# Decayed multi-head attention plus a top-two expert feed-forward layer

A Trainium2 kernel in raw Bass, and a series of changes to it. Each change is traced through the code, then its result is given.

The vector engine normalises `x_sb` in place, and the tensor engine projects queries, keys, values and router logits through PSUM banks 4 to 7 for each of four batches. A bound on the query and key norms sets `flag`, and each engine that takes part in attention branches on it. The fast branch takes scores per unit (one head and two key tiles), which the vector engine mends, the scalar engine exponentiates and the tensor engine multiplies with `v_sb`; the other branch runs a softmax with its maximum. Eight experts per batch then accumulate into `acc`, and a second normalisation, the output projection and the residual form `z`. Engines are ordered only by counting semaphores.

## The inputs

The reference program's inputs, by name, type and shape:

~~~text
L0_attn_x: float32 [4, 512, 128]
L0_attn_Wq: float32 [128, 128]
L0_attn_Wk: float32 [128, 128]
L0_attn_Wv: float32 [128, 128]
L0_attn_Wo: float32 [128, 128]
L0_attn_W_down_kv: float32 [128, 32]
L0_attn_W_up_k: float32 [32, 128]
L0_attn_W_up_v: float32 [32, 128]
L0_ffn_Wr: float32 [8, 128]
L0_ffn_br: float32 [8]
L0_ffn_W1: float32 [8, 512, 128]
L0_ffn_b1: float32 [8, 512]
L0_ffn_W2: float32 [8, 128, 512]
L0_ffn_b2: float32 [8, 128]
L0_ffn_ln_w: float32 [128]
L0_ffn_ln_b: float32 [128]
~~~

## The kernel

This version passes the check below.

~~~python
import concourse.bass as bass
from concourse import mybir
from contextlib import ExitStack
fp32 = mybir.dt.float32
bf16 = mybir.dt.bfloat16
i32 = mybir.dt.int32
ALU = mybir.AluOpType
ACT = mybir.ActivationFunctionType
AX = mybir.AxisListType
P = 128
B, S, D = 4, 512, 128
HEADS, HD = 16, 8
LATENT = 32
EXPERTS, F = 8, 512
QT = S // P
TILES = B * QT
PAIRS = B * HEADS
FC = F // P
CLAMP = 10000.0
SCALE = 1.0 / (float(D) ** 0.5 + 1e-8)
SLOTS = 2
SAFE = 64.0
GROUP = 4
GROUPS = PAIRS // GROUP
UNITS = 2 * PAIRS
QUADS = UNITS // GROUP
SCORE_SLOTS = 3
OUT_BANK, TURN_BANK = 6, 7
HALVES = ((0, 3), (1, 2))
PARTS = 3
PRODUCTS = [(0, 0), (0, 1), (1, 0), (0, 2), (2, 0), (1, 1)]
VW = HD + 1
def build(nc, x, wq, wk, wv, wo, w_down, w_up_k, w_up_v, w_router, b_router, w1, b1, w2, b2, ln_w, ln_b,
          decay, identity, fold, mend, head_ones, out):
    with ExitStack() as ctx:
        def sb(name, shape, dt=fp32):
            return ctx.enter_context(nc.sbuf_tensor(name, shape, dt))
        def sem(name):
            return ctx.enter_context(nc.semaphore(name))
        x_sb = sb("x_sb", [P, TILES, D])
        xn = x_sb
        xnT = sb("xnT", [D, TILES * P])
        wq_sb, wk_sb, wv_sb, wo_sb = (sb(n, [D, D]) for n in ("wq_sb", "wk_sb", "wv_sb", "wo_sb"))
        wq_cols = sb("wq_cols", [D, D])
        wdown_sb = sb("wdown_sb", [D, LATENT])
        wup_sb = sb("wup_sb", [LATENT, 2, D])
        wkvT_sb = sb("wkvT_sb", [D, D])
        wlatT_sb = sb("wlatT_sb", [LATENT, D])
        wrec_sb = sb("wrec_sb", [D, 2, D])
        wr_sb = sb("wr_sb", [EXPERTS, D])
        wrT_sb = sb("wrT_sb", [D, EXPERTS])
        rows_sb = sb("rows_sb", [1, EXPERTS + 2 * D])
        rows_bc = sb("rows_bc", [P, EXPERTS + 2 * D])
        ones_row = sb("ones_row", [1, P])
        b1_sb = sb("b1_sb", [EXPERTS * FC, P])
        b1T_sb = sb("b1T_sb", [P, EXPERTS * FC])
        b2_sb = sb("b2_sb", [EXPERTS, D])
        w_raw = sb("w_raw", [P, 2, EXPERTS * FC, P])
        w1_sb, w2_sb = w_raw[:, 0], w_raw[:, 1]
        probs_fast = w_raw[:].rearrange("p a b c -> p (a b c)").rearrange("p (q g n) -> p q g n", q=2, g=GROUP)
        w1T = sb("w1T", [D, EXPERTS * FC, P])
        w2T = sb("w2T", [P, EXPERTS * FC, D])
        ident = sb("ident", [P, P])
        stats = sb("stats", [P, TILES, 6])
        mv = sb("mv", [P, TILES, 2])
        std = sb("std", [P, TILES])
        rstd = sb("rstd", [P, TILES])
        newton = sb("newton", [P, 3, TILES])
        logits = sb("logits", [P, TILES, EXPERTS])
        rank = sb("rank", [P, TILES, EXPERTS])
        first = sb("first", [P, TILES, EXPERTS])
        second = sb("second", [P, TILES, EXPERTS])
        pick = sb("pick", [P, TILES, EXPERTS])
        top = sb("top", [P, 8, TILES])
        cw = sb("cw", [P, TILES, EXPERTS])
        qT_sb = sb("qT_sb", [D, TILES * P])
        kT_sb = sb("kT_sb", [D, TILES * P])
        v_sb = sb("v_sb", [P, TILES, HEADS, VW])
        attn = qT_sb[:].rearrange("p (t h d) -> p t h d", t=TILES, h=HEADS)
        fold_sb = sb("fold_sb", [P, 2, S])
        mend_sb = sb("mend_sb", [P, S])
        ones_f = sb("ones_f", [P, HEADS])
        ones_b = sb("ones_b", [P, HEADS], bf16)
        squares = sb("squares", [P, 2, S], bf16)
        square_sums = sb("square_sums", [P, 2 * B])
        finite = sb("finite", [P, 2 * B])
        all_finite = sb("all_finite", [P, 1])
        norm_max = sb("norm_max", [HEADS, B, 2])
        bound = sb("bound", [HEADS, B])
        bound_max = sb("bound_max", [HEADS, 1])
        verdict = sb("verdict", [1, 4])
        flag = sb("flag", [1, 1], i32)
        folded = sb("folded", [P, S])
        parts = sb("parts", [P, 2, PARTS, S], bf16)
        out_heads = sb("out_heads", [P, S])
        inv_fast = sb("inv_fast", [P, QT, GROUP, 1])
        stacked = sb("stacked", [P, 2, 2, HEADS, S], bf16)
        q_rows, k_rows = stacked[:, 0], stacked[:, 1]
        words = stacked[:].rearrange("p a b h s -> p (a b h s)").bitcast(fp32)
        spot = [0]
        def over(n, size, part=P):
            a = words[0:part, spot[0]:spot[0] + n * size].rearrange("p (n s) -> p n s", n=n)
            spot[0] += n * size
            return a
        decay_sb = over(QT, S)
        q_head, k_head = over(SLOTS, S, HD), over(SLOTS, S, HD)
        clipped, decayed, probs, probsT = (over(SLOTS, S) for _ in range(4))
        spot[0] = 0
        hidden = over(2 * FC, S).rearrange("p (a c) s -> p a c s", a=2)
        cwT = over(TILES, P, EXPERTS)
        x_again = over(TILES, D)
        z = over(TILES, D)
        row_max = sb("row_max", [P, SLOTS])
        neg_max = sb("neg_max", [P, SLOTS])
        row_sum = sb("row_sum", [P, SLOTS])
        inv_sum = sb("inv_sum", [P, SLOTS])
        acc = xn
        attnT = kT_sb[:].rearrange("p (t f) -> p t f", t=TILES)
        ps = ctx.enter_context(nc.psum_tensor("ps", [P, 8, 512], fp32))
        q_scr = nc.dram_tensor("q_scr", (PAIRS, HD, S), fp32, kind="Internal").ap()
        k_scr = nc.dram_tensor("k_scr", (PAIRS, HD, S), fp32, kind="Internal").ap()
        x_in = [sem(f"x_in{b}") for b in range(B)]
        small_in, w1_in, w2_in, decay_in = sem("small_in"), sem("w1_in"), sem("w2_in"), sem("decay_in")
        scratch_out, stored = sem("scratch_out"), sem("stored")
        head_in = [sem(f"head_in{u}") for u in range(SLOTS)]
        dve, gen_step = sem("dve_step"), sem("gen_step")
        ones_set, kv_sum, var_ready, std_ready, xn_ready = (
            sem(n) for n in ("ones_set", "kv_sum", "var_ready", "std_ready", "xn_ready"))
        prep_psum, prep_copied = sem("prep_psum"), sem("prep_copied")
        xnT_psum, xnT_ready = sem("xnT_psum"), sem("xnT_ready")
        wT_psum, wT_ready = sem("wT_psum"), sem("wT_ready")
        proj_psum, qk_ready, v_ready, logits_ready = (
            sem(n) for n in ("proj_psum", "qk_ready", "v_ready", "logits_ready"))
        gap_ready, gap_exp = sem("gap_ready"), sem("gap_exp")
        scores_ready, scores_read, max_ready, probs_ready = (
            sem(n) for n in ("scores_ready", "scores_read", "max_ready", "probs_ready"))
        probsT_psum, probsT_ready, attn_psum, attn_read = (
            sem(n) for n in ("probsT_psum", "probsT_ready", "attn_psum", "attn_read"))
        cw_ready, cwT_psum, cwT_ready, bias_psum, acc_ready = (
            sem(n) for n in ("cw_ready", "cwT_psum", "cwT_ready", "bias_psum", "acc_ready"))
        x_back = sem("x_back")
        const_in, zeroed, v_ones = sem("const_in"), sem("zeroed"), sem("v_ones")
        squares_ready, norms_psum, norms_read, checks_ready, checks_psum, flag_ready = (
            sem(n) for n in ("squares_ready", "norms_psum", "norms_read", "checks_ready", "checks_psum", "flag_ready"))
        parts_ready = sem("parts_ready")
        rows_in = [sem(f"rows_in{u}") for u in range(2)]
        pool_step = sem("pool_step")
        fast_scores, fast_fixed, fast_probs, fast_used, fast_out, fast_heads, fast_outT, fast_done = (
            sem(n) for n in ("fast_scores", "fast_fixed", "fast_probs", "fast_used", "fast_out", "fast_heads",
                             "fast_outT", "fast_done"))
        fast_step, after_step = sem("fast_step"), sem("after_step")
        hidden_psum, hidden_ready, y_psum, y_read = (
            sem(n) for n in ("hidden_psum", "hidden_ready", "y_psum", "y_read"))
        attnT_psum, attnT_ready, wo_psum, z_var, z_std, out_ready = (
            sem(n) for n in ("attnT_psum", "attnT_ready", "wo_psum", "z_var", "z_std", "out_ready"))
        w_groups = 2 * EXPERTS
        def head_rows(ap, b):
            return ap[:, b * S:(b + 1) * S]
        def split(eng, waiter, then, b, sides):
            waiter.wait_ge(const_in, 32)
            for side in sides:
                kept = (qT_sb, kT_sb)[side]
                buf = folded[:]
                waiter.wait_ge(qk_ready, 2 * b + side + 1)
                if b:
                    waiter.wait_ge(rows_in[(b - 1) % 2], len(PRODUCTS) * 2 * 16 * ((b - 1) // 2 + 1))
                then(eng.tensor_tensor(buf, kept[:, b * S:(b + 1) * S], fold_sb[:, side, :], ALU.mult))
                then(eng.tensor_copy(parts[:, side, 0, :], buf), parts_ready)
                then(eng.tensor_tensor(buf, buf, parts[:, side, 0, :], ALU.subtract))
                then(eng.tensor_copy(parts[:, side, 1, :], buf), parts_ready)
                then(eng.tensor_tensor(parts[:, side, 2, :], buf, parts[:, side, 1, :],
                                       ALU.subtract), parts_ready)
        block = ctx.enter_context(nc.Block())
        @block.gpsimd
        def _(pool):
            steps = [0]
            def then(ins, signal=None):
                if signal is None:
                    steps[0] += 1
                    ins.then_inc(pool_step, 1)
                    pool.wait_ge(pool_step, steps[0])
                else:
                    ins.then_inc(signal, 1)
                    done[0] += 1
                    pool.wait_ge(signal, done[0])
            done = [2 * PARTS]
            nc.gpsimd.memset(stacked[:], 0.0).then_inc(zeroed, 1)
            nc.gpsimd.memset(v_sb[:, :, :, HD:VW], 1.0).then_inc(v_ones, 1)
            pool.wait_ge(parts_ready, 2 * PARTS)
            split(nc.gpsimd, pool, then, 1, (0, 1))
            pool.wait_ge(flag_ready, 1)
            fast = pool.value_load(flag[0:1, 0:1], min_val=0, max_val=1)
            with pool.If(fast == 1):
                for b in range(2, B):
                    split(nc.gpsimd, pool, then, b, (0, 1))
        @block.sync
        def _(sp):
            for b in range(B):
                sp.dma_start(x_sb[:, b * QT:(b + 1) * QT, :],
                             x[b].rearrange("(t p) d -> p t d", p=P)).then_inc(x_in[b], 16)
            for dst, src in ((ident[:], identity), (wk_sb[:], wk), (wv_sb[:], wv), (wq_sb[:], wq),
                             (wdown_sb[:], w_down), (wup_sb[:, 0, :], w_up_k), (wup_sb[:, 1, :], w_up_v),
                             (wr_sb[:], w_router), (wo_sb[:], wo),
                             (b1_sb[:], b1.rearrange("e (c p) -> (e c) p", p=P)), (b2_sb[:], b2),
                             (rows_sb[0:1, 0:EXPERTS], b_router.rearrange("(a n) -> a n", a=1)),
                             (rows_sb[0:1, EXPERTS:EXPERTS + D], ln_w.rearrange("(a n) -> a n", a=1)),
                             (rows_sb[0:1, EXPERTS + D:], ln_b.rearrange("(a n) -> a n", a=1)), (ones_f[:], head_ones)):
                sp.dma_start(dst, src).then_inc(small_in, 16)
            sp.dma_start(fold_sb[:], fold).then_inc(const_in, 16)
            sp.dma_start(mend_sb[:], mend).then_inc(const_in, 16)
            sp.dma_start(w1_sb, w1.rearrange("e (c p) h -> p (e c) h", p=P)).then_inc(w1_in, 16)
            sp.dma_start(w2_sb.rearrange("p (e c) f -> p e (c f)", c=FC),
                         w2.rearrange("e h f -> h e f")).then_inc(w2_in, 16)
            sp.wait_ge(zeroed, 1)
            def stack_rows(b):
                for side in range(2):
                    for part in range(PARTS):
                        sp.wait_ge(parts_ready, (b * 2 + side) * PARTS + part + 1)
                        for n, product in enumerate(PRODUCTS):
                            if product[side] == part:
                                sp.dma_start(stacked[n * HD:(n + 1) * HD, side, b % 2, :, :],
                                             parts[:, side, part, :]).then_inc(rows_in[b % 2], 16)
            stack_rows(0)
            stack_rows(1)
            sp.wait_ge(flag_ready, 1)
            fast = sp.value_load(flag[0:1, 0:1], min_val=0, max_val=1)
            for b in range(2):
                sp.wait_ge(rows_in[b], len(PRODUCTS) * 2 * 16)
            with sp.If(fast == 1):
                for b in range(2, B):
                    sp.wait_ge(fast_scores, (b - 1) * UNITS // B)
                    stack_rows(b)
            with sp.Else():
                sp.wait_ge(qk_ready, 2 * B)
                sp.dma_start(decay_sb, decay.rearrange("(t p) k -> p t k", p=P)).then_inc(decay_in, 16)
                for sc, src in ((q_scr, qT_sb), (k_scr, kT_sb)):
                    for b in range(B):
                        sp.dma_start(sc[b * HEADS:(b + 1) * HEADS].rearrange("h d s -> d h s"),
                                     head_rows(src, b)).then_inc(scratch_out, 16)
                sp.wait_ge(scratch_out, 2 * B * 16)
                def load_head(pair, u):
                    sp.dma_start(q_head[:, u:u + 1, :], q_scr[bass.ds(pair, 1)].rearrange("a d s -> d a s")).then_inc(head_in[u], 16)
                    sp.dma_start(k_head[:, u:u + 1, :], k_scr[bass.ds(pair, 1)].rearrange("a d s -> d a s")).then_inc(head_in[u], 16)
                for u in range(SLOTS):
                    load_head(u, u)
                with sp.Fori(0, PAIRS // SLOTS - 1) as m:
                    n = m * SLOTS
                    for u in range(SLOTS):
                        sp.wait_ge(scores_ready, (n + (u + 1)) * QT)
                        load_head(n + (SLOTS + u), u)
            sp.wait_ge(cwT_psum, 1)
            for b in range(B):
                sp.dma_start(x_again[:, b * QT:(b + 1) * QT, :], x[b].rearrange("(t p) d -> p t d", p=P)).then_inc(x_back, 16)
            for t in range(TILES):
                sp.wait_ge(out_ready, t + 1)
                sp.dma_start(out[t // QT, (t % QT) * P:(t % QT + 1) * P, :], z[:, t, :]).then_inc(stored, 16)
            sp.wait_ge(stored, TILES * 16)
        @block.tensor
        def _(pe):
            pe.wait_ge(small_in, 15 * 16)
            pe.wait_ge(ones_set, 1)
            nc.tensor.transpose(ps[:, 0, 0:EXPERTS], wr_sb[:], ident[0:EXPERTS, 0:EXPERTS])
            nc.tensor.transpose(ps[:, 0, 8:40], b1_sb[:], ident[0:32, 0:32]).then_inc(prep_psum, 1)
            nc.tensor.matmul(ps[:, 1, 0:EXPERTS + 2 * D], ones_row[:], rows_sb[:], start=True, stop=True).then_inc(prep_psum, 1)
            pe.wait_ge(kv_sum, 1)
            nc.tensor.transpose(ps[:, 2, 0:D], wk_sb[:], ident[:]).then_inc(prep_psum, 1)
            pe.wait_ge(prep_copied, 3)
            nc.tensor.matmul(ps[0:LATENT, 3, 0:D], wdown_sb[:], wkvT_sb[:], start=True, stop=True).then_inc(prep_psum, 1)
            pe.wait_ge(prep_copied, 4)
            nc.tensor.matmul(ps[:, 5, 0:2 * D], wlatT_sb[:], wup_sb[:].rearrange("l a d -> l (a d)"),
                             start=True, stop=True).then_inc(prep_psum, 1)
            pe.wait_ge(prep_copied, 5)
            for b in range(B):
                pe.wait_ge(xn_ready, (b + 1) * QT)
                for t in range(QT):
                    last = nc.tensor.transpose(ps[:, b, t * P:(t + 1) * P], xn[:, b * QT + t, :], ident[:])
                last.then_inc(xnT_psum, 1)
            def norms(b):
                pe.wait_ge(squares_ready, 2 * (b + 1))
                if b:
                    pe.wait_ge(norms_read, b)
                for side in range(2):
                    last = nc.tensor.matmul(ps[0:HEADS, side, :], ones_b[:], squares[:, side, :], start=True, stop=True)
                last.then_inc(norms_psum, 1)
            for b in range(B):
                tok = slice(b * S, (b + 1) * S)
                pe.wait_ge(xnT_ready, b + 1)
                if b:
                    pe.wait_ge(qk_ready, 2 * b)
                    pe.wait_ge(v_ready, b)
                    pe.wait_ge(logits_ready, b)
                nc.tensor.matmul(ps[:, 4, :], wq_cols[:], xnT[:, tok], start=True, stop=True)
                nc.tensor.matmul(ps[:, 5, :], wrec_sb[:, 0, :], xnT[:, tok], start=True, stop=True)
                for t in range(QT):
                    tile = xnT[:, (b * QT + t) * P:(b * QT + t + 1) * P]
                    nc.tensor.matmul(ps[:, 6, t * D:(t + 1) * D], tile, wrec_sb[:, 1, :], start=True, stop=True)
                for t in range(QT):
                    tile = xnT[:, (b * QT + t) * P:(b * QT + t + 1) * P]
                    last = nc.tensor.matmul(ps[:, 7, t * EXPERTS:(t + 1) * EXPERTS], tile, wrT_sb[:], start=True, stop=True)
                last.then_inc(proj_psum, 1)
                if b:
                    norms(b - 1)
            norms(B - 1)
            pe.wait_ge(checks_ready, 1)
            nc.tensor.transpose(ps[0:1, 2, 0:P], all_finite[:], ident[:])
            nc.tensor.transpose(ps[0:1, 2, P:P + HEADS], bound_max[:], ident[0:HEADS, 0:HEADS]).then_inc(checks_psum, 1)
            for g in range(w_groups):
                src, loaded = (w1_sb, w1_in) if g < EXPERTS else (w2_sb, w2_in)
                pe.wait_ge(loaded, 16)
                if g == 0:
                    pe.wait_ge(norms_read, B)
                    pe.wait_ge(flag_ready, 1)
                if g >= 4:
                    pe.wait_ge(wT_ready, g - 3)
                for c in range(FC):
                    last = nc.tensor.transpose(ps[:, g % 4, c * P:(c + 1) * P],
                                               src[:, (g % EXPERTS) * FC + c, :], ident[:])
                last.then_inc(wT_psum, 1)
            pe.wait_ge(wT_ready, w_groups)
            pe.wait_ge(qk_ready, 2 * B)
            pe.wait_ge(v_ready, B)
            fast = pe.value_load(flag[0:1, 0:1], min_val=0, max_val=1)
            with pe.If(fast == 1):
                def scores(n):
                    group, half, g = n // (2 * GROUP), n // GROUP % 2, n % GROUP
                    b, h = divmod(group * GROUP + g, HEADS)
                    if n % (UNITS // B) == 0:
                        pe.wait_ge(rows_in[b % 2], (b // 2 + 1) * len(PRODUCTS) * 2 * 16)
                    if n >= SCORE_SLOTS:
                        pe.wait_ge(fast_probs, n - SCORE_SLOTS + 1)
                    for k in range(2):
                        keys = HALVES[half][k] * P
                        last = nc.tensor.matmul(ps[:, 2 * (n % SCORE_SLOTS) + k, :], k_rows[:, b % 2, h, keys:keys + P],
                                                q_rows[:, b % 2, h, :], start=True, stop=True)
                    last.then_inc(fast_scores, 1)
                def outputs(quad, k):
                    group, half = divmod(quad, 2)
                    tile = HALVES[half][k]
                    first_tile, last_tile = (half, k) == (0, 0), (half, k) == (1, 1)
                    if k == 0:
                        pe.wait_ge(fast_probs, (quad + 1) * GROUP)
                    if first_tile and group:
                        pe.wait_ge(fast_heads, group)
                    for g in range(GROUP):
                        b, h = divmod(group * GROUP + g, HEADS)
                        last = nc.tensor.matmul(ps[32 * g:32 * g + VW, OUT_BANK, :], v_sb[:, b * QT + tile, h, :],
                                                probs_fast[:, quad % 2, g, k * S:(k + 1) * S],
                                                start=first_tile, stop=last_tile)
                    if k == 1:
                        last.then_inc(fast_used, 1)
                def turn(group):
                    pe.wait_ge(fast_heads, group + 1)
                    if group:
                        pe.wait_ge(fast_done, group)
                    for t in range(QT):
                        last = nc.tensor.transpose(ps[:, TURN_BANK, t * P:(t + 1) * P], out_heads[:, t * P:(t + 1) * P], ident[:])
                    last.then_inc(fast_outT, 1)
                pe.wait_ge(v_ones, 1)
                for n in range(UNITS + 3 * GROUP):
                    if n < UNITS:
                        scores(n)
                    quad, at = divmod(n - GROUP - 2, GROUP)
                    if 0 <= quad < QUADS and at < 2:
                        outputs(quad, at)
                    group, at = divmod(n - 4 * GROUP, 2 * GROUP)
                    if group >= 0 and at == 0:
                        turn(group)
                pe.wait_ge(fast_done, GROUPS)
            with pe.Else():
                def scores(pair, u, t):
                    s = t % SLOTS
                    nc.tensor.matmul(ps[:, s, :], q_head[:, u, t * P:(t + 1) * P], k_head[:, u, :],
                                     start=True, stop=True).then_inc(scores_ready, 1)
                def transposes(s):
                    for k in range(QT):
                        last = nc.tensor.transpose(ps[:, 2 + s, k * P:(k + 1) * P], probs[:, s, k * P:(k + 1) * P], ident[:])
                    last.then_inc(probsT_psum, 1)
                def outputs(b, h, s):
                    for k in range(QT):
                        last = nc.tensor.matmul(ps[:, 4 + s, 0:HD], probsT[:, s, k * P:(k + 1) * P],
                                                v_sb[:, bass.ds(b * QT + k, 1), bass.ds(h, 1), 0:HD], start=(k == 0), stop=(k == QT - 1))
                    last.then_inc(attn_psum, 1)
                with pe.Fori(0, B) as b, pe.Fori(0, HEADS // SLOTS) as m:
                    n = b * HEADS + m * SLOTS
                    for u in range(SLOTS):
                        pe.wait_ge(head_in[u], (n * 16 + 32))
                        for t in range(QT):
                            s = t % SLOTS
                            step = (n + u) * QT + t
                            scores(n + u, u, t)
                            pe.wait_ge(probs_ready, step + 1)
                            transposes(s)
                            pe.wait_ge(probsT_ready, step + 1)
                            outputs(b, m * SLOTS + u, s)
                pe.wait_ge(attn_read, PAIRS * QT)
            pe.wait_ge(cw_ready, 1)
            for g in range(4):
                for t in range(4):
                    last = nc.tensor.transpose(ps[0:EXPERTS, g, t * P:(t + 1) * P], cw[:, g * 4 + t, :], ident[:])
            last.then_inc(cwT_psum, 1)
            pe.wait_ge(cwT_ready, 1)
            for g in range(4):
                for t in range(4):
                    last = nc.tensor.matmul(ps[:, g, t * D:(t + 1) * D], cwT[:, g * 4 + t, :], b2_sb[:], start=True, stop=True)
            last.then_inc(bias_psum, 1)
            pe.wait_ge(acc_ready, 1)
            with pe.Fori(0, B) as b:
                for e in range(EXPERTS):
                    for c in range(FC):
                        if e:
                            pe.wait_ge(hidden_ready, b * (EXPERTS * FC) + ((e - 1) * FC + c + 1))
                        nc.tensor.matmul(ps[:, c, :], w1T[:, e * FC + c, :], xnT[:, bass.ds(b * S, S)],
                                         start=True, stop=True).then_inc(hidden_psum, 1)
                    pe.wait_ge(hidden_ready, b * (EXPERTS * FC) + (e + 1) * FC)
                    if e:
                        pe.wait_ge(y_read, b * EXPERTS + e)
                    for c in range(FC):
                        for t in range(QT):
                            last = nc.tensor.matmul(ps[:, 4 + e % 2, t * D:(t + 1) * D],
                                                    hidden[:, e % 2, c, t * P:(t + 1) * P], w2T[:, e * FC + c, :],
                                                    start=(c == 0 and t == 0), stop=(c == FC - 1 and t == QT - 1),
                                                    skip_group_check=True)
                    last.then_inc(y_psum, 1)
            for b in range(B):
                for t in range(QT):
                    last = nc.tensor.transpose(ps[:, b, t * P:(t + 1) * P],
                                               attn[:, b * QT + t, :, :].rearrange("p h d -> p (h d)"), ident[:])
                last.then_inc(attnT_psum, 1)
            pe.wait_ge(y_read, B * EXPERTS)
            for b in range(B):
                pe.wait_ge(attnT_ready, b + 1)
                for t in range(QT):
                    last = nc.tensor.matmul(ps[:, 4 + b, t * D:(t + 1) * D], attnT[:, b * QT + t, :], wo_sb[:],
                                            start=True, stop=True)
                last.then_inc(wo_psum, 1)
        @block.scalar
        def _(act):
            act.wait_ge(var_ready, 1)
            nc.scalar.activation(std[:], newton[:, 0, :], ACT.Sqrt).then_inc(std_ready, 1)
            for b in range(B):
                act.wait_ge(xnT_psum, b + 1)
                nc.scalar.copy(xnT[:, b * S:(b + 1) * S], ps[:, b, :]).then_inc(xnT_ready, 1)
            for b in range(B):
                tok = slice(b * S, (b + 1) * S)
                act.wait_ge(proj_psum, b + 1)
                if b:
                    act.wait_ge(norms_psum, b)
                for side, (kept, scale) in enumerate(((qT_sb, SCALE), (kT_sb, 1.0))):
                    nc.scalar.activation(squares[:, side, :], ps[:, 4 + side, :], ACT.Square, scale=scale,
                                         accum_out=square_sums[:, 2 * b + side:2 * b + side + 1]).then_inc(squares_ready, 1)
                    nc.scalar.mul(kept[:, tok], ps[:, 4 + side, :], scale).then_inc(qk_ready, 1)
            for g in range(0, w_groups):
                dst = w1T if g < EXPERTS else w2T
                act.wait_ge(wT_psum, g + 1)
                nc.scalar.copy(dst[:, (g % EXPERTS) * FC:(g % EXPERTS + 1) * FC, :],
                               ps[:, g % 4, :].rearrange("p (c f) -> p c f", c=FC)).then_inc(wT_ready, 1)
            act.wait_ge(gap_ready, 1)
            nc.scalar.activation(top[:, 5, :], top[:, 4, :], ACT.Exp).then_inc(gap_exp, 1)
            act.wait_ge(flag_ready, 1)
            fast = act.value_load(flag[0:1, 0:1], min_val=0, max_val=1)
            with act.If(fast == 1):
                for n in range(UNITS):
                    quad, g = divmod(n, GROUP)
                    act.wait_ge(fast_fixed, n + 1)
                    if quad >= 2 and g == 0:
                        act.wait_ge(fast_used, quad - 1)
                    nc.scalar.activation(probs_fast[:, quad % 2, g, :].rearrange("p (k q) -> p k q", k=2),
                                         ps[:, 2 * (n % SCORE_SLOTS):2 * (n % SCORE_SLOTS) + 2, :], ACT.Exp).then_inc(fast_probs, 1)
            with act.Else():
                with act.Fori(0, PAIRS) as n:
                    for t in range(QT):
                        s = t % SLOTS
                        step = n * QT + t
                        act.wait_ge(max_ready, step + 1)
                        nc.scalar.activation(probs[:, s, :], decayed[:, s, :], ACT.Exp, bias=neg_max[:, s:s + 1],
                                             accum_out=row_sum[:, s:s + 1]).then_inc(probs_ready, 1)
                        act.wait_ge(probsT_psum, step + 1)
                        nc.scalar.copy(probsT[:, s, :], ps[:, 2 + s, :]).then_inc(probsT_ready, 1)
            with act.Fori(0, B) as b:
                for e in range(EXPERTS):
                    if e >= 2:
                        act.wait_ge(y_psum, b * EXPERTS + (e - 1))
                    for c in range(FC):
                        act.wait_ge(hidden_psum, b * (EXPERTS * FC) + (e * FC + c + 1))
                        nc.scalar.activation(hidden[:, e % 2, c, :], ps[:, c, :], ACT.Gelu,
                                             bias=b1T_sb[:, e * FC + c:e * FC + c + 1]).then_inc(hidden_ready, 1)
            for b in range(B):
                act.wait_ge(attnT_psum, b + 1)
                nc.scalar.copy(attnT[:, b * QT:(b + 1) * QT, :], ps[:, b, :].rearrange("p (t f) -> p t f", t=QT)).then_inc(attnT_ready, 1)
            act.wait_ge(z_var, 1)
            nc.scalar.activation(std[:], newton[:, 0, :], ACT.Sqrt).then_inc(z_std, 1)
        @block.vector
        def _(v):
            steps = [0]
            split_done = [0]
            def then(ins, signal=None):
                if signal is None:
                    steps[0] += 1
                    ins.then_inc(dve, 1)
                    v.wait_ge(dve, steps[0])
                else:
                    ins.then_inc(signal, 1)
                    split_done[0] += 1
                    v.wait_ge(signal, split_done[0])
            def refine_rstd(var, eps, waits, signal, done):
                then(nc.vector.tensor_scalar(newton[:, 0, :], var, eps, None, ALU.add))
                nc.vector.tensor_copy(newton[:, 1, :], newton[:, 0, :]).then_inc(signal, 1)
                v.wait_ge(done, 1)
                then(nc.vector.reciprocal(rstd[:], std[:]))
                then(nc.vector.tensor_tensor(newton[:, 2, :], rstd[:], rstd[:], ALU.mult))
                then(nc.vector.tensor_tensor(newton[:, 2, :], newton[:, 2, :], newton[:, 0, :], ALU.mult))
                then(nc.vector.tensor_scalar(newton[:, 2, :], newton[:, 2, :], -0.5, 1.5, ALU.mult, ALU.add))
                then(nc.vector.tensor_tensor(rstd[:], rstd[:], newton[:, 2, :], ALU.mult))
            nc.vector.memset(ones_row[:], 1.0).then_inc(ones_set, 1)
            for e in range(EXPERTS):
                last = nc.vector.memset(rank[:, :, e:e + 1], float(EXPERTS - e))
            then(last)
            for b in range(B):
                v.wait_ge(x_in[b], 16)
                for t in range(b * QT, (b + 1) * QT):
                    last = nc.vector.bn_stats(stats[:, t, :], x_sb[:, t, :])
            then(last)
            for t in range(TILES):
                last = nc.vector.bn_aggr(mv[:, t, :], stats[:, t, :])
            then(last)
            refine_rstd(mv[:, :, 1], 1e-5, None, var_ready, std_ready)
            for t in range(TILES):
                nc.vector.tensor_scalar(xn[:, t, :], x_sb[:, t, :], mv[:, t, 0:1], rstd[:, t:t + 1],
                                        ALU.subtract, ALU.mult).then_inc(xn_ready, 1)
            v.wait_ge(small_in, 15 * 16)
            nc.vector.tensor_tensor(wk_sb[:], wk_sb[:], wv_sb[:], ALU.add).then_inc(kv_sum, 1)
            then(nc.vector.tensor_copy(wq_cols[:].rearrange("p (d h) -> p d h", h=HEADS),
                                       wq_sb[:].rearrange("p (h d) -> p d h", d=HD)))
            then(nc.vector.tensor_copy(ones_b[:], ones_f[:]))
            v.wait_ge(prep_psum, 1)
            nc.vector.tensor_copy(wrT_sb[:], ps[:, 0, 0:EXPERTS])
            nc.vector.tensor_copy(b1T_sb[:], ps[:, 0, 8:40]).then_inc(prep_copied, 1)
            v.wait_ge(prep_psum, 2)
            nc.vector.tensor_copy(rows_bc[:], ps[:, 1, 0:EXPERTS + 2 * D]).then_inc(prep_copied, 1)
            v.wait_ge(prep_psum, 3)
            nc.vector.tensor_copy(wkvT_sb[:], ps[:, 2, 0:D]).then_inc(prep_copied, 1)
            v.wait_ge(prep_psum, 4)
            nc.vector.tensor_copy(wlatT_sb[:], ps[0:LATENT, 3, 0:D]).then_inc(prep_copied, 1)
            v.wait_ge(prep_psum, 5)
            then(nc.vector.tensor_copy(wrec_sb[:, 0, :].rearrange("p (d h) -> p d h", h=HEADS),
                                       ps[:, 5, 0:D].rearrange("p (h d) -> p d h", d=HD)))
            nc.vector.tensor_copy(wrec_sb[:, 1, :], ps[:, 5, D:2 * D]).then_inc(prep_copied, 1)
            def norm_maxima(b):
                v.wait_ge(norms_psum, b + 1)
                nc.vector.tensor_reduce(norm_max[:, b, :], ps[0:HEADS, 0:2, :], AX.X, ALU.max).then_inc(norms_read, 1)
            def check_range():
                v.wait_ge(squares_ready, 2 * B)
                then(nc.vector.tensor_scalar(finite[:], square_sums[:], 1e30, None, ALU.is_le))
                v.wait_ge(norms_read, B)
                then(nc.vector.tensor_reduce(all_finite[:], finite[:], AX.X, ALU.min))
                then(nc.vector.tensor_tensor(bound[:], norm_max[:, :, 0], norm_max[:, :, 1], ALU.mult))
                nc.vector.tensor_reduce(bound_max[:], bound[:], AX.X, ALU.max).then_inc(checks_ready, 1)
                v.wait_ge(checks_psum, 1)
                then(nc.vector.tensor_reduce(verdict[:, 0:1], ps[0:1, 2, 0:P], AX.X, ALU.min))
                then(nc.vector.tensor_reduce(verdict[:, 1:2], ps[0:1, 2, P:P + HEADS], AX.X, ALU.max))
                then(nc.vector.tensor_scalar(verdict[:, 2:3], verdict[:, 1:2], SAFE * SAFE, None, ALU.is_le))
                nc.vector.tensor_tensor(flag[:], verdict[:, 2:3], verdict[:, 0:1], ALU.mult).then_inc(flag_ready, 1)
            for b in range(B):
                v.wait_ge(proj_psum, b + 1)
                nc.vector.tensor_copy(v_sb[:, b * QT:(b + 1) * QT, :, 0:HD],
                                      ps[:, 6, :].rearrange("p (k h d) -> p k h d", k=QT, h=HEADS)).then_inc(v_ready, 1)
                nc.vector.tensor_tensor(logits[:, b * QT:(b + 1) * QT, :],
                                        ps[:, 7, 0:QT * EXPERTS].rearrange("p (t e) -> p t e", t=QT),
                                        rows_bc[:, None, 0:EXPERTS].to_broadcast([P, QT, EXPERTS]), ALU.add).then_inc(logits_ready, 1)
                if b:
                    norm_maxima(b - 1)
                if b == 0:
                    split(nc.vector, v, then, 0, (0, 1))
            norm_maxima(B - 1)
            v.wait_ge(v_ready, B)
            then(nc.vector.memset(ps[:, OUT_BANK, :], 0.0))
            check_range()
            v.wait_ge(logits_ready, B)
            def top_one(values, largest, onehot):
                ranks = top[:, 2, :]
                then(nc.vector.tensor_reduce(largest, values, AX.X, ALU.max))
                then(nc.vector.tensor_tensor(pick[:], values, largest.unsqueeze(2).to_broadcast([P, TILES, EXPERTS]), ALU.is_equal))
                then(nc.vector.tensor_tensor(pick[:], pick[:], rank[:], ALU.mult))
                then(nc.vector.tensor_reduce(ranks, pick[:], AX.X, ALU.max))
                then(nc.vector.tensor_tensor(onehot, rank[:], ranks.unsqueeze(2).to_broadcast([P, TILES, EXPERTS]), ALU.is_equal))
            top_one(logits[:], top[:, 0, :], first[:])
            then(nc.vector.scalar_tensor_tensor(logits[:], first[:], -3.0e38, logits[:], ALU.mult, ALU.add))
            top_one(logits[:], top[:, 1, :], second[:])
            nc.vector.tensor_tensor(top[:, 4, :], top[:, 1, :], top[:, 0, :], ALU.subtract).then_inc(gap_ready, 1)
            v.wait_ge(gap_exp, 1)
            then(nc.vector.tensor_scalar(top[:, 6, :], top[:, 5, :], 1.0, None, ALU.add))
            then(nc.vector.reciprocal(top[:, 6, :], top[:, 6, :]))
            then(nc.vector.tensor_tensor(top[:, 7, :], top[:, 5, :], top[:, 6, :], ALU.mult))
            then(nc.vector.tensor_tensor(first[:], first[:], top[:, 6, :].unsqueeze(2).to_broadcast([P, TILES, EXPERTS]), ALU.mult))
            then(nc.vector.tensor_tensor(second[:], second[:], top[:, 7, :].unsqueeze(2).to_broadcast([P, TILES, EXPERTS]), ALU.mult))
            nc.vector.tensor_tensor(cw[:], first[:], second[:], ALU.add).then_inc(cw_ready, 1)
            v.wait_ge(flag_ready, 1)
            fast = v.value_load(flag[0:1, 0:1], min_val=0, max_val=1)
            with v.If(fast == 1):
                v.wait_ge(const_in, 32)
                def heads(group):
                    v.wait_ge(fast_used, 2 * (group + 1))
                    if group:
                        v.wait_ge(fast_outT, group)
                    nc.vector.tensor_copy(out_heads[:], ps[:, OUT_BANK, :]).then_inc(fast_heads, 1)
                def normalise(group):
                    b, h = divmod(group * GROUP, HEADS)
                    v.wait_ge(fast_outT, group + 1)
                    if group:
                        v.wait_ge(fast_done, group)
                    turned = ps[:, TURN_BANK, :].rearrange("p (t g w) -> p t g w", t=QT, g=GROUP)
                    nc.vector.reciprocal(inv_fast[:], turned[:, :, :, HD:VW]).then_inc(fast_step, 1)
                    v.wait_ge(fast_step, group + 1)
                    nc.vector.tensor_tensor(attn[:, b * QT:(b + 1) * QT, h:h + GROUP, :], turned[:, :, :, 0:HD],
                                            inv_fast[:].to_broadcast([P, QT, GROUP, HD]), ALU.mult).then_inc(fast_done, 1)
                for n in range(UNITS + 3 * GROUP):
                    if n < UNITS:
                        half = n // GROUP % 2
                        v.wait_ge(fast_scores, n + 1)
                        for k, tile in enumerate(HALVES[half]):
                            wide = (tile + 1) * P
                            scores = ps[:, 2 * (n % SCORE_SLOTS) + k, 0:wide]
                            last = nc.vector.tensor_tensor(scores, scores, mend_sb[:, S - wide:], ALU.mult)
                        last.then_inc(fast_fixed, 1)
                    group, at = divmod(n - 3 * GROUP, 2 * GROUP)
                    if 0 <= group < GROUPS and at == 0:
                        heads(group)
                    group, at = divmod(n - 4 * GROUP, 2 * GROUP)
                    if group >= 0 and at == 2:
                        normalise(group)
            with v.Else():
                v.wait_ge(decay_in, 16)
                base = 0
                LOOP = 3
                with v.Fori(0, B) as b, v.Fori(0, HEADS) as h:
                    n = b * HEADS + h
                    for t in range(QT):
                        s = t % SLOTS
                        step = n * QT + t
                        v.wait_ge(scores_ready, step + 1)
                        nc.vector.tensor_scalar(clipped[:, s, :], ps[:, s, :], CLAMP, -CLAMP, ALU.min, ALU.max).then_inc(scores_read, 1)
                        v.wait_ge(scores_read, step + 1)
                        nc.vector.tensor_tensor(decayed[:, s, :], clipped[:, s, :], decay_sb[:, t, :], ALU.mult).then_inc(gen_step, 1)
                        v.wait_ge(gen_step, step * LOOP + (base + 1))
                        nc.vector.tensor_reduce(row_max[:, s:s + 1], decayed[:, s, :], AX.X, ALU.max).then_inc(gen_step, 1)
                        v.wait_ge(gen_step, step * LOOP + (base + 2))
                        nc.vector.tensor_scalar(neg_max[:, s:s + 1], row_max[:, s:s + 1], -1.0, None, ALU.mult).then_inc(max_ready, 1)
                        v.wait_ge(probs_ready, step + 1)
                        nc.vector.reciprocal(inv_sum[:, s:s + 1], row_sum[:, s:s + 1]).then_inc(gen_step, 1)
                        v.wait_ge(gen_step, step * LOOP + (base + 3))
                        v.wait_ge(attn_psum, step + 1)
                        nc.vector.tensor_scalar(attn[:, bass.ds(b * QT + t, 1), bass.ds(h, 1), :], ps[:, 4 + s, 0:HD].unsqueeze(1).unsqueeze(1), inv_sum[:, s:s + 1], None,
                                                ALU.mult).then_inc(attn_read, 1)
            v.wait_ge(cwT_psum, 1)
            then(nc.vector.tensor_copy(cwT.rearrange("e t p -> e (t p)"), ps[0:EXPERTS, 0:4, :].rearrange("e g p -> e (g p)")))
            nc.vector.tensor_copy(top[:, 3, :], top[:, 2, :]).then_inc(cwT_ready, 1)
            v.wait_ge(bias_psum, 1)
            nc.vector.tensor_tensor(acc[:], ps[:, 0:4, :].rearrange("p g (t d) -> p (g t) d", t=4), xn[:], ALU.add).then_inc(acc_ready, 1)
            v.wait_ge(acc_ready, 1)
            with v.Fori(0, B) as b:
                for e in range(EXPERTS):
                    v.wait_ge(y_psum, b * EXPERTS + (e + 1))
                    if e:
                        v.wait_ge(y_read, b * EXPERTS + e)
                    for t in range(QT):
                        tile = acc[:, bass.ds(b * QT + t, 1), :]
                        last = nc.vector.scalar_tensor_tensor(
                            tile, ps[:, 4 + e % 2, t * D:(t + 1) * D], cw[:, bass.ds(b * QT + t, 1), e], tile,
                            ALU.mult, ALU.add)
                    last.then_inc(y_read, 1)
            v.wait_ge(y_read, B * EXPERTS)
            for t in range(TILES):
                last = nc.vector.bn_stats(stats[:, t, :], acc[:, t, :])
            then(last)
            for t in range(TILES):
                last = nc.vector.bn_aggr(mv[:, t, :], stats[:, t, :])
            then(last)
            refine_rstd(mv[:, :, 1], 1e-12, None, z_var, z_std)
            for t in range(TILES):
                last = nc.vector.tensor_scalar(z[:, t, :], acc[:, t, :], mv[:, t, 0:1], rstd[:, t:t + 1],
                                               ALU.subtract, ALU.mult)
            then(last)
            wide = lambda a: rows_bc[:, None, EXPERTS + a * D:EXPERTS + (a + 1) * D].to_broadcast([P, TILES, D])
            then(nc.vector.tensor_tensor(z, z, wide(0), ALU.mult))
            then(nc.vector.tensor_tensor(z, z, wide(1), ALU.add))
            v.wait_ge(x_back, B * 16)
            then(nc.vector.tensor_tensor(z, z, x_again, ALU.add))
            v.wait_ge(wo_psum, B)
            for t in range(TILES):
                nc.vector.tensor_tensor(z[:, t, :], ps[:, 4 + t // QT, (t % QT) * D:(t % QT + 1) * D], z[:, t, :],
                                        ALU.add).then_inc(out_ready, 1)
NAMES = ["L0_attn_x", "L0_attn_Wq", "L0_attn_Wk", "L0_attn_Wv", "L0_attn_Wo", "L0_attn_W_down_kv",
         "L0_attn_W_up_k", "L0_attn_W_up_v", "L0_ffn_Wr", "L0_ffn_br", "L0_ffn_W1", "L0_ffn_b1",
         "L0_ffn_W2", "L0_ffn_b2", "L0_ffn_ln_w", "L0_ffn_ln_b"]
def kernel(**inputs):
    import numpy as np
    import concourse.bacc as bacc
    from concourse.bass_utils import run_bass_kernel_spmd
    nc = bacc.Bacc("TRN2", target_bir_lowering=False, num_devices=1)
    arrays = {name: np.ascontiguousarray(inputs[name]) for name in NAMES}
    at = np.arange(S, dtype=np.float32)
    arrays["decay"] = np.exp(np.float32(-0.01 * 0.01) * np.abs(at[:, None] - at[None, :])).astype(np.float32)
    rate = 0.01 * 0.01
    place = np.arange(S, dtype=np.float64)
    arrays["fold"] = np.ascontiguousarray(np.broadcast_to(
        np.stack([np.exp(-rate * place), np.exp(rate * place)]).astype(np.float32), (P, 2, S)))
    arrays["mend"] = np.exp(-2 * rate * np.maximum(place[S - P:, None] - place[None, :], 0)).astype(np.float32)
    arrays["head_ones"] = np.tile(np.eye(HEADS, dtype=np.float32), (HD, 1))
    arrays["identity"] = np.eye(P, dtype=np.float32)
    arrays = {n: arrays[n] for n in NAMES + ["decay", "identity", "fold", "mend", "head_ones"]}
    aps = [nc.dram_tensor(n, a.shape, mybir.dt.from_np(a.dtype), kind="ExternalInput").ap() for n, a in arrays.items()]
    out = nc.dram_tensor("out", (B, S, D), fp32, kind="ExternalOutput").ap()
    build(nc, *aps, out)
    result = run_bass_kernel_spmd(nc, [arrays], core_ids=[0])
    return result.results[0]["out"]
~~~

## The check

Each version is built for the chip and then run in the instruction-level simulator with its race detector on. The run must end, and the outputs must be finite and agree with the reference within bounds. A version can fail by a data race (a PSUM bank conflict among them), a semaphore race, a deadlock, NaN or inf, wrong values, a read of memory that it has not written, or a refusal by the build. The simulator fills memory that was never written with NaN and refuses most reads of bytes that still belong to an earlier tile.

## Change 1, to the kernel above

~~~diff
--- before.py
+++ after.py
@@ -407,13 +407,11 @@
             with pe.Fori(0, B) as b:
                 for e in range(EXPERTS):
                     for c in range(FC):
-                        if e:
-                            pe.wait_ge(hidden_ready, b * (EXPERTS * FC) + ((e - 1) * FC + c + 1))
+                        pe.wait_ge(hidden_ready, b * (EXPERTS * FC) + max(e - 1, 0) * FC + (c + 1 if e else 0))
                         nc.tensor.matmul(ps[:, c, :], w1T[:, e * FC + c, :], xnT[:, bass.ds(b * S, S)],
                                          start=True, stop=True).then_inc(hidden_psum, 1)
                     pe.wait_ge(hidden_ready, b * (EXPERTS * FC) + (e + 1) * FC)
-                    if e:
-                        pe.wait_ge(y_read, b * EXPERTS + e)
+                    pe.wait_ge(y_read, b * EXPERTS + max(e - 1, 0))
                     for c in range(FC):
                         for t in range(QT):
                             last = nc.tensor.matmul(ps[:, 4 + e % 2, t * D:(t + 1) * D],
~~~

The change makes two tensor-engine waits in the expert loop unconditional, giving `hidden_ready` a target at the first expert too and lowering the `y_read` target by one for every later expert. Two things are to be checked: whether the `y_read` count proves bank `4 + e % 2` has been read before it is rewritten, and whether the `hidden_ready` count covers the last Gelu read of `ps[:, c, :]`.

For each expert the vector engine reads four slices of bank `4 + e % 2` and then does `last.then_inc(y_read, 1)`, so `y_read` is b*8 + e + 1 once expert e is read. Expert e from 2 on rewrites the bank of expert e - 2, whose read gives b*8 + e - 1, exactly the new target. Experts 0 and 1 rewrite the banks of experts 6 and 7 of the previous batch; those reads give b*8 - 1 and b*8, and the target is b*8. In batch 0 the target is 0, but `pe.wait_ge(acc_ready, 1)` and the waits that close the attention branches already lie behind. The bank is always free.

Each Gelu adds one to `hidden_ready`, 32 per batch. For e from 1 on the target is still b*32 + (e - 1)*4 + c + 1, the Gelu of expert e - 1 on bank c. At e = 0 bank c was last read by expert 7 of the previous batch, at count b*32 - 3 + c, and the target b*32 covers c = 3; in batch 0 it was last read by the vector engine's add that signals `acc_ready`, already waited for. That batch's own wait at e = 7 already demanded b*32, so nothing new blocks.

Verdict: it passes the check.

Result: the version passed the check.

## Change 2, to the kernel above

~~~diff
--- before.py
+++ after.py
@@ -26,7 +26,6 @@
 QUADS = UNITS // GROUP
 SCORE_SLOTS = 3
 OUT_BANK, TURN_BANK = 6, 7
-HALVES = ((0, 3), (1, 2))
 PARTS = 3
 PRODUCTS = [(0, 0), (0, 1), (1, 0), (0, 2), (2, 0), (1, 1)]
 VW = HD + 1
@@ -78,7 +77,7 @@
         v_sb = sb("v_sb", [P, TILES, HEADS, VW])
         attn = qT_sb[:].rearrange("p (t h d) -> p t h d", t=TILES, h=HEADS)
         fold_sb = sb("fold_sb", [P, 2, S])
-        mend_sb = sb("mend_sb", [P, S])
+        mend_sb = [sb(f"mend_sb{half}", [P, 2, (2 * half + 2) * P]) for half in range(2)]
         ones_f = sb("ones_f", [P, HEADS])
         ones_b = sb("ones_b", [P, HEADS], bf16)
         squares = sb("squares", [P, 2, S], bf16)
@@ -157,7 +156,7 @@
         def head_rows(ap, b):
             return ap[:, b * S:(b + 1) * S]
         def split(eng, waiter, then, b, sides):
-            waiter.wait_ge(const_in, 32)
+            waiter.wait_ge(const_in, 48)
             for side in sides:
                 kept = (qT_sb, kT_sb)[side]
                 buf = folded[:]
@@ -207,7 +206,9 @@
                              (rows_sb[0:1, EXPERTS + D:], ln_b.rearrange("(a n) -> a n", a=1)), (ones_f[:], head_ones)):
                 sp.dma_start(dst, src).then_inc(small_in, 16)
             sp.dma_start(fold_sb[:], fold).then_inc(const_in, 16)
-            sp.dma_start(mend_sb[:], mend).then_inc(const_in, 16)
+            for half in range(2):
+                sp.dma_start(mend_sb[half][:], mend[2 * half * P:(2 * half + 2) * P, 0:(2 * half + 2) * P]
+                             .rearrange("(t p) q -> p t q", p=P)).then_inc(const_in, 16)
             sp.dma_start(w1_sb, w1.rearrange("e (c p) h -> p (e c) h", p=P)).then_inc(w1_in, 16)
             sp.dma_start(w2_sb.rearrange("p (e c) f -> p e (c f)", c=FC),
                          w2.rearrange("e h f -> h e f")).then_inc(w2_in, 16)
@@ -329,23 +330,22 @@
                     if n >= SCORE_SLOTS:
                         pe.wait_ge(fast_probs, n - SCORE_SLOTS + 1)
                     for k in range(2):
-                        keys = HALVES[half][k] * P
+                        keys = (2 * half + k) * P
                         last = nc.tensor.matmul(ps[:, 2 * (n % SCORE_SLOTS) + k, :], k_rows[:, b % 2, h, keys:keys + P],
                                                 q_rows[:, b % 2, h, :], start=True, stop=True)
                     last.then_inc(fast_scores, 1)
                 def outputs(quad, k):
                     group, half = divmod(quad, 2)
-                    tile = HALVES[half][k]
-                    first_tile, last_tile = (half, k) == (0, 0), (half, k) == (1, 1)
+                    tile = 2 * half + k
                     if k == 0:
                         pe.wait_ge(fast_probs, (quad + 1) * GROUP)
-                    if first_tile and group:
+                    if tile == 0 and group:
                         pe.wait_ge(fast_heads, group)
                     for g in range(GROUP):
                         b, h = divmod(group * GROUP + g, HEADS)
                         last = nc.tensor.matmul(ps[32 * g:32 * g + VW, OUT_BANK, :], v_sb[:, b * QT + tile, h, :],
                                                 probs_fast[:, quad % 2, g, k * S:(k + 1) * S],
-                                                start=first_tile, stop=last_tile)
+                                                start=(tile == 0), stop=(tile == QT - 1))
                     if k == 1:
                         last.then_inc(fast_used, 1)
                 def turn(group):
@@ -365,6 +365,7 @@
                     group, at = divmod(n - 4 * GROUP, 2 * GROUP)
                     if group >= 0 and at == 0:
                         turn(group)
+                turn(GROUPS - 1)
                 pe.wait_ge(fast_done, GROUPS)
             with pe.Else():
                 def scores(pair, u, t):
@@ -597,7 +598,7 @@
             v.wait_ge(flag_ready, 1)
             fast = v.value_load(flag[0:1, 0:1], min_val=0, max_val=1)
             with v.If(fast == 1):
-                v.wait_ge(const_in, 32)
+                v.wait_ge(const_in, 48)
                 def heads(group):
                     v.wait_ge(fast_used, 2 * (group + 1))
                     if group:
@@ -616,18 +617,18 @@
                 for n in range(UNITS + 3 * GROUP):
                     if n < UNITS:
                         half = n // GROUP % 2
+                        wide = (2 * half + 2) * P
+                        scores = ps[:, 2 * (n % SCORE_SLOTS):2 * (n % SCORE_SLOTS) + 2, 0:wide]
                         v.wait_ge(fast_scores, n + 1)
-                        for k, tile in enumerate(HALVES[half]):
-                            wide = (tile + 1) * P
-                            scores = ps[:, 2 * (n % SCORE_SLOTS) + k, 0:wide]
-                            last = nc.vector.tensor_tensor(scores, scores, mend_sb[:, S - wide:], ALU.mult)
-                        last.then_inc(fast_fixed, 1)
+                        nc.vector.tensor_tensor(scores, scores, mend_sb[half][:],
+                                                ALU.mult).then_inc(fast_fixed, 1)
                     group, at = divmod(n - 3 * GROUP, 2 * GROUP)
                     if 0 <= group < GROUPS and at == 0:
                         heads(group)
                     group, at = divmod(n - 4 * GROUP, 2 * GROUP)
                     if group >= 0 and at == 2:
                         normalise(group)
+                normalise(GROUPS - 1)
             with v.Else():
                 v.wait_ge(decay_in, 16)
                 base = 0
@@ -704,7 +705,7 @@
     place = np.arange(S, dtype=np.float64)
     arrays["fold"] = np.ascontiguousarray(np.broadcast_to(
         np.stack([np.exp(-rate * place), np.exp(rate * place)]).astype(np.float32), (P, 2, S)))
-    arrays["mend"] = np.exp(-2 * rate * np.maximum(place[S - P:, None] - place[None, :], 0)).astype(np.float32)
+    arrays["mend"] = np.exp(-2 * rate * np.maximum(place[:, None] - place[None, :], 0)).astype(np.float32)
     arrays["head_ones"] = np.tile(np.eye(HEADS, dtype=np.float32), (HD, 1))
     arrays["identity"] = np.eye(P, dtype=np.float32)
     arrays = {n: arrays[n] for n in NAMES + ["decay", "identity", "fold", "mend", "head_ones"]}
~~~

The change takes key tiles in ascending order, mends each unit with one multiply from `mend_sb[half]`, and adds `turn(GROUPS - 1)` and `normalise(GROUPS - 1)` after their loops. Two things are to be checked: whether `mend_sb[half]` matches the key tiles and query columns of `scores`, and whether every group gets exactly one `turn` and one `normalise`, with `TURN_BANK` accesses ordered by `fast_outT` and `fast_done`.

`mend` is now 512 by 512, key by query, and block t, row p of `mend_sb[half]` is key (2*half + t)*128 + p over the first 256 or 512 queries. Bank k of a unit holds keys from `keys = (2 * half + k) * P`, and `scores` covers the same `wide` columns. In half 0 every query from 256 on exceeds every key, so its factor is 1. The factors match.

Both loops run n to 139. `divmod(n - 4 * GROUP, 2 * GROUP)` gives group 15 with `at` 0 at n = 136 and `at` 2 at n = 138, so the loops already hold `turn(15)` and `normalise(15)`. The added `turn(GROUPS - 1)` waits for `fast_heads` 16 and `fast_done` 15, which the first `turn(15)` already needed, so it may rewrite bank 7 at once. The loop's `normalise(15)` waits for `fast_outT` 16, reached by the first turn, and `fast_done` 15. Its `reciprocal` reads `TURN_BANK` unordered against the added turn's four transposes.

The added `normalise` also finds `fast_step` already at 16, but stands later in the vector queue. The Trainium skill's PSUM page says such accesses collide without arbitration.

Verdict: it fails with a data race.

Result: the version failed with a data race.

~~~text
PsumBankConflict: PSUM bank conflict (core 0): DVE READ(ps) and the earlier PE WRITE(ps) both use PSUM bank 7, partitions 0-31, and nothing orders them: the earlier instruction is PE instruction #716 and engine DVE is only synchronized with PE instructions through #712. Two engines may not access one 2048-byte PSUM bank within the same 32-partition quadrant at the same time, reads included and whether or not their bytes overlap (here partitions 0-127 on PE and 0-127 on DVE): the bank is one single-ported RAM per partition and the hardware does not arbitrate. On trn2 the NEFF runs to completion and NRT reports TRAINIUM_NC_ERROR_TYPE_PSUM_COLLISION (NRT_EXEC_COMPLETED_WITH_ERR, code 1004), a colliding read can return corrupted data and a colliding Activation or DVE write is mostly dropped; measured for every pairing of a PE write, an Activation read or write and a DVE read or write in one block, clean across quadrants and across banks. Order the two with a semaphore wait, or put them on different banks. (neuron-cc's scheduler fences such pairs, in a pass concourse does not run; Tile serializes the accesses to each PSUM bank.)
[cut]
~~~

## Change 3, to the kernel above

~~~diff
--- before.py
+++ after.py
@@ -26,7 +26,6 @@
 QUADS = UNITS // GROUP
 SCORE_SLOTS = 3
 OUT_BANK, TURN_BANK = 6, 7
-HALVES = ((0, 3), (1, 2))
 PARTS = 3
 PRODUCTS = [(0, 0), (0, 1), (1, 0), (0, 2), (2, 0), (1, 1)]
 VW = HD + 1
@@ -78,7 +77,7 @@
         v_sb = sb("v_sb", [P, TILES, HEADS, VW])
         attn = qT_sb[:].rearrange("p (t h d) -> p t h d", t=TILES, h=HEADS)
         fold_sb = sb("fold_sb", [P, 2, S])
-        mend_sb = sb("mend_sb", [P, S])
+        mend_sb = [sb(f"mend_sb{half}", [P, 2, (2 * half + 2) * P]) for half in range(2)]
         ones_f = sb("ones_f", [P, HEADS])
         ones_b = sb("ones_b", [P, HEADS], bf16)
         squares = sb("squares", [P, 2, S], bf16)
@@ -157,7 +156,7 @@
         def head_rows(ap, b):
             return ap[:, b * S:(b + 1) * S]
         def split(eng, waiter, then, b, sides):
-            waiter.wait_ge(const_in, 32)
+            waiter.wait_ge(const_in, 48)
             for side in sides:
                 kept = (qT_sb, kT_sb)[side]
                 buf = folded[:]
@@ -207,7 +206,9 @@
                              (rows_sb[0:1, EXPERTS + D:], ln_b.rearrange("(a n) -> a n", a=1)), (ones_f[:], head_ones)):
                 sp.dma_start(dst, src).then_inc(small_in, 16)
             sp.dma_start(fold_sb[:], fold).then_inc(const_in, 16)
-            sp.dma_start(mend_sb[:], mend).then_inc(const_in, 16)
+            for half in range(2):
+                sp.dma_start(mend_sb[half][:], mend[2 * half * P:(2 * half + 2) * P, 0:(2 * half + 2) * P]
+                             .rearrange("(t p) q -> p t q", p=P)).then_inc(const_in, 16)
             sp.dma_start(w1_sb, w1.rearrange("e (c p) h -> p (e c) h", p=P)).then_inc(w1_in, 16)
             sp.dma_start(w2_sb.rearrange("p (e c) f -> p e (c f)", c=FC),
                          w2.rearrange("e h f -> h e f")).then_inc(w2_in, 16)
@@ -329,23 +330,22 @@
                     if n >= SCORE_SLOTS:
                         pe.wait_ge(fast_probs, n - SCORE_SLOTS + 1)
                     for k in range(2):
-                        keys = HALVES[half][k] * P
+                        keys = (2 * half + k) * P
                         last = nc.tensor.matmul(ps[:, 2 * (n % SCORE_SLOTS) + k, :], k_rows[:, b % 2, h, keys:keys + P],
                                                 q_rows[:, b % 2, h, :], start=True, stop=True)
                     last.then_inc(fast_scores, 1)
                 def outputs(quad, k):
                     group, half = divmod(quad, 2)
-                    tile = HALVES[half][k]
-                    first_tile, last_tile = (half, k) == (0, 0), (half, k) == (1, 1)
+                    tile = 2 * half + k
                     if k == 0:
                         pe.wait_ge(fast_probs, (quad + 1) * GROUP)
-                    if first_tile and group:
+                    if tile == 0 and group:
                         pe.wait_ge(fast_heads, group)
                     for g in range(GROUP):
                         b, h = divmod(group * GROUP + g, HEADS)
                         last = nc.tensor.matmul(ps[32 * g:32 * g + VW, OUT_BANK, :], v_sb[:, b * QT + tile, h, :],
                                                 probs_fast[:, quad % 2, g, k * S:(k + 1) * S],
-                                                start=first_tile, stop=last_tile)
+                                                start=(tile == 0), stop=(tile == QT - 1))
                     if k == 1:
                         last.then_inc(fast_used, 1)
                 def turn(group):
@@ -597,7 +597,7 @@
             v.wait_ge(flag_ready, 1)
             fast = v.value_load(flag[0:1, 0:1], min_val=0, max_val=1)
             with v.If(fast == 1):
-                v.wait_ge(const_in, 32)
+                v.wait_ge(const_in, 48)
                 def heads(group):
                     v.wait_ge(fast_used, 2 * (group + 1))
                     if group:
@@ -616,12 +616,11 @@
                 for n in range(UNITS + 3 * GROUP):
                     if n < UNITS:
                         half = n // GROUP % 2
+                        wide = (2 * half + 2) * P
+                        scores = ps[:, 2 * (n % SCORE_SLOTS):2 * (n % SCORE_SLOTS) + 2, 0:wide]
                         v.wait_ge(fast_scores, n + 1)
-                        for k, tile in enumerate(HALVES[half]):
-                            wide = (tile + 1) * P
-                            scores = ps[:, 2 * (n % SCORE_SLOTS) + k, 0:wide]
-                            last = nc.vector.tensor_tensor(scores, scores, mend_sb[:, S - wide:], ALU.mult)
-                        last.then_inc(fast_fixed, 1)
+                        nc.vector.tensor_tensor(scores, scores, mend_sb[half][:],
+                                                ALU.mult).then_inc(fast_fixed, 1)
                     group, at = divmod(n - 3 * GROUP, 2 * GROUP)
                     if 0 <= group < GROUPS and at == 0:
                         heads(group)
@@ -704,7 +703,7 @@
     place = np.arange(S, dtype=np.float64)
     arrays["fold"] = np.ascontiguousarray(np.broadcast_to(
         np.stack([np.exp(-rate * place), np.exp(rate * place)]).astype(np.float32), (P, 2, S)))
-    arrays["mend"] = np.exp(-2 * rate * np.maximum(place[S - P:, None] - place[None, :], 0)).astype(np.float32)
+    arrays["mend"] = np.exp(-2 * rate * np.maximum(place[:, None] - place[None, :], 0)).astype(np.float32)
     arrays["head_ones"] = np.tile(np.eye(HEADS, dtype=np.float32), (HD, 1))
     arrays["identity"] = np.eye(P, dtype=np.float32)
     arrays = {n: arrays[n] for n in NAMES + ["decay", "identity", "fold", "mend", "head_ones"]}
~~~

The change replaces the `HALVES` tile pairing with ascending key tiles and mends both banks of a unit in one multiply by a per-half `mend_sb`, loaded by two transfers. Two things are to be checked: whether `mend_sb[half]` holds the right factor for each key and query that `scores` covers, and whether every reader of `fold_sb` or `mend_sb` waits for all three transfers on `const_in`.

The array `mend` now holds exp(-2 * rate * max(key - query, 0)) for all 512 keys and queries. `mend_sb[half]` takes rows 256*half to 256*half + 255, so block t, row p is key (2*half + t)*128 + p. Bank k of a unit is filled from `keys = (2 * half + k) * P`, and `scores` spans both banks and columns 0 to `wide`, 256 or 512. In half 0 the uncovered queries, 256 and up, exceed every key, where the factor is 1. `outputs` uses `tile = 2 * half + k` for `v_sb`, starts at tile 0 and stops at tile 3, so values meet their own keys.

`const_in` gets 16 from `fold_sb` and 16 from each half of `mend_sb`: 48. `fold_sb` is read only in `split`, behind `waiter.wait_ge(const_in, 48)` on the vector and pool engines. `mend_sb` is read only behind `v.wait_ge(const_in, 48)`. Since 48 is the sum of all increments, it means all three transfers landed, and the sync engine issues them before its first wait, so the count is reached.

Verdict: it passes the check.

Result: the version passed the check.
